# Graph layer with layer norms and a routed top-2 expert MLP

A Trainium2 kernel in raw Bass, and a series of changes to it. Each change is traced through the code, then its result is given.

The first block walks 26 rows of up to 128 nodes, each in six column groups: the tensor engine transposes adjacency blocks into `tp`, the scalar and vector engines split them into high and low parts in `adjT`, and matmuls against `hid` accumulate in `acc`. Each finished row is normalised and scored by `gate`, the vector engine picks two experts for each node and a slot in each, and Pool scatters the rows into `x_rows`, while expert weights pass through `wst` to be split as well. `slot_tables` then turns the expert counts into tables for 33 tiles of 256 slots. The second block runs those tiles: sync loads `xr` and `b2t`, the tensor engine runs `up` and `down`, the vector and scalar engines finish the result, and Pool adds it into `sums`, which is copied to `out`. Explicit semaphore counts order the engines within each block, and many buffers have two slots.

## The inputs

The reference program's inputs, by name, type and shape:

~~~text
x: float32 [3327, 256]
adj: float32 [3327, 3327]
L0_gnn_W: float32 [256]
L0_ffn_W1: float32 [8, 256, 1024]
L0_ffn_b1: float32 [8, 1024]
L0_ffn_W2: float32 [8, 1024, 256]
L0_ffn_b2: float32 [8, 256]
L0_ffn_Wg: float32 [256, 8]
L0_ffn_bg: float32 [8]
~~~

## The kernel

This version passes the check below. Parts that the changes do not touch are left out, as marked.

~~~python
import concourse.bass as bass
from concourse import mybir
from contextlib import ExitStack
f32 = mybir.dt.float32
f16 = mybir.dt.float16
bf16 = mybir.dt.bfloat16
i32 = mybir.dt.int32
u32 = mybir.dt.uint32
ALU = mybir.AluOpType
ACT = mybir.ActivationFunctionType
AX = mybir.AxisListType
P = 128
N = 3327
D = 256
H = 1024
E = 8
TOPK = 2
EPS = 1e-5
NT = (N + P - 1) // P
NP = NT * P
LAST = N - (NT - 1) * P
LAST16 = LAST // 16 * 16
KD = D // P
KH = H // P
GROUPS = [(0, 5), (5, 5), (10, 4), (14, 4), (18, 4), (22, 4)]
NG = len(GROUPS)
GW = 5 * P
NBUF = 3
AHEAD = 2
PAIRS = NT // 2
S_ADJ = 2.0 ** 6
S_HID = 2.0 ** 4
S_W = 2.0 ** 8
S_X = 2.0 ** 5
S_H = 2.0 ** 4
NH = 2
S = NH * P
TILES = (TOPK * N + E * (S - 1)) // S
LEAST = (TOPK * N + S - 1) // S
CAP = (N + S - 1) // S * S + S
SPARE = E * CAP
DUMP = SPARE + (TILES - LEAST) * S
XROWS = DUMP + TOPK
C_SLO, C_SHI, C_ELO, C_TOK, XW = D, D + 1, D + 2, D + 3, D + 4
SROWS = NP + S
def gnn_moe(nc, x, adj, gnn_w, w1, b1, w2, b2, wg, bg, out):
    ctx = ExitStack()
    with ctx:
        def sb(name, shape, dt):
            return ctx.enter_context(nc.sbuf_tensor(name, shape, dt))
        def pb(name, shape, dt=f32):
            return ctx.enter_context(nc.psum_tensor(name, shape, dt))
        def sem(name):
            return ctx.enter_context(nc.semaphore(name))
        x_rows = nc.dram_tensor("x_rows", [XROWS, XW], f32, kind="Internal").ap()
        sums = nc.dram_tensor("sums", [SROWS, D], f32, kind="Internal").ap()
# ... lines 57 to 116 left out
        XCUT = [0, 5, 10, 15, 20, NT - 1]
# ... lines 118 to 138 left out
        def need(eng, s, v):
            if not isinstance(v, int) or v > 0:
                eng.wait_ge(s, v)
        def hold(eng):
            eng.nop(nofuse=True)
        HIDDEN_BY = []
# ... lines 145 to 155 left out
        def load_rows(eng, dst, src, i, s):
            if isinstance(i, int) and i == NT - 1:
                eng.dma_start(dst[0:LAST16], src[i * P:i * P + LAST16, :]).then_inc(s, 16)
                eng.dma_start(dst[LAST16:LAST], src[i * P + LAST16:N, :]).then_inc(s, 16)
            else:
                eng.dma_start(dst, src[bass.ds(i * P, P), :]).then_inc(s, 16)
        def two(i):
            return 2 if isinstance(i, int) and i == NT - 1 else 1
        def words(region):
            return region.rearrange("p a b c -> p (a b c)").bitcast(f32)
        KB = KH // 2
        pool_f = words(hid[:, :, :, :])
        hsp = pool_f[:, 0:4096].bitcast(f16).rearrange("p (s v c n) -> p s v c n", s=2, v=2, c=KH)
        h32 = pool_f[:, 4096:5120].rearrange("p (a c n) -> p a c n", a=2, c=2)
        ysum = pool_f[:, 5120:5120 + NH * D].rearrange("p (h d) -> p h d", h=NH)
        b2t = pool_f[:, 5632:5632 + 2 * D].rearrange("p (s d) -> p s d", s=2)
        pool_t = adj_in[:, :, :].rearrange("p a b -> p (a b)")
        yrow = pool_t[:, 0:2 * NH * D].rearrange("p (s h d) -> p s h d", s=2, h=NH)
        xr = pool_t[:, 1024:1024 + 2 * NH * XW].rearrange("p (s h w) -> p s h w", s=2, h=NH)
        xT = pool_t[:, 2560:3584].bitcast(f16).rearrange("p (s v k n) -> p s v k n", s=2, v=2, k=KD)
        pool_w = wst[:, :, :].rearrange("p a b -> p (a b)")
        cmp_n = pool_w[:, 0:E * NT].rearrange("p (e k) -> p e k", e=E)
        cmp_t = pool_w[:, 512:512 + TILES * E].rearrange("p (t e) -> p t e", e=E)
        cmp_w = pool_w[:, 1024:1024 + TILES * E].rearrange("p (t e) -> p t e", e=E)
        e_raw, start_t, base_f = (pool_w[:, 1536 + 64 * i:1536 + 64 * i + TILES] for i in range(3))
        h_ps = [tp[a // 2][:, 512 * (a % 2):512 * (a % 2) + 512].rearrange("p (c n) -> p c n", c=2)
                for a in range(KB)]
        xT_ps = small[:, :].rearrange("p (k n) -> p k n", k=KD)
        b1_ps = acc[0][:, 0, 0:E * KH]
        N16 = N // 16 * 16
        KT = -(-N // S)
        thr = sb("thr", [P, KT], f32)
        one_e = sb("one_e", [P, E], f32)
        filled = sb("filled", [P, E], f32)
        cum = sb("cum", [P, E], f32)
        e_f = sb("e_f", [P, TILES], f32)
        e_i = sb("e_i", [P, TILES], i32)
        base_i = sb("base_i", [P, TILES], i32)
        padat = sb("padat", [P, E], i32)
        sexp = pool_w[:, 1792:1800].rearrange("p (s h c) -> p s h c", s=2, h=NH)
        ssum, srec, high, wd, wf, wn, wt = (
            pool_w[:, 1800 + 4 * n:1804 + 4 * n].rearrange("p (s h) -> p s h", s=2) for n in range(7))
        zi = sb("zi", [P, 2, NH], i32)
        total_done, tstep, tables, b1_done, b1_rdy, pad_st, out_st = [
            sem(s) for s in ("total_done", "tstep", "tables", "b1_done", "b1_rdy", "pad_st", "out_st")]
        xr_ld = [sem(f"xr_ld{i}") for i in range(2)]
        b2_ld = [sem(f"b2_ld{i}") for i in range(2)]
        xT_done, xT_hi, xT_lo, h_done, h32_rdy, h_hi, h_lo, y_done, ya_rdy, yb_rdy, y_rdy, z_st = [
            sem(s) for s in ("xT_done", "xT_hi", "xT_lo", "h_done", "h32_rdy", "h_hi", "h_lo", "y_done", "ya_rdy",
                             "yb_rdy", "y_rdy", "z_st")]
        sexp_rdy, ssum_rdy, srec_rdy, high_rdy, zi_rdy, wd_rdy, wf_rdy, wn_rdy, wt_rdy = [
            sem(s) for s in ("sexp_rdy", "ssum_rdy", "srec_rdy", "high_rdy", "zi_rdy", "wd_rdy", "wf_rdy",
                             "wn_rdy", "wt_rdy")]
        LOOPED = (TILES - 3) // 2
        def tiles(eng, body):
            for t in range(4):
                body(t, t % 2, t // 2)
            with eng.Fori(2, LOOPED) as q:
                for s in range(2):
                    body(2 * q + s, s, q)
            for t in range(2 * LOOPED, TILES):
                body(t, t % 2, t // 2)
        def there(t):
            return not isinstance(t, int) or 0 <= t < TILES
        with nc.Block() as block:
            @block.sync
            def _(sp):
                sp.wait_ge(tail_zero, 1)
                for n, (t0, t1) in enumerate(zip(XCUT, XCUT[1:])):
                    sp.dma_start(x_all[:, t0:t1, :],
                                 x[t0 * P:t1 * P, :].rearrange("(t p) d -> p t d", p=P)).then_inc(x_in[n], 16)
                load_rows(sp, x_all[:, NT - 1, :], x, NT - 1, x_in[-1])
                sp.dma_start(wrow[:, :], gnn_w.rearrange("(a d) -> a d", a=1).to_broadcast((P, D))) \
                    .then_inc(const_ld, 16)
                sp.dma_start(wgs[:, :, :], wg.rearrange("(k p) e -> p k e", p=P)).then_inc(const_ld, 16)
                sp.dma_start(bgs[:, :], bg.rearrange("(a e) -> a e", a=1).to_broadcast((P, E))) \
                    .then_inc(const_ld, 16)
                sp.dma_start(b1r[:, :], b1.rearrange("e (c p) -> (e c) p", p=P)).then_inc(const_ld, 16)
                def load_weights(e, u):
                    src = w1[bass.ds(e, 1), u * P:(u + 1) * P, :].rearrange("a p h -> p (a h)") if u < KD else \
                        w2[bass.ds(e, 1), (u - KD) * 4 * P:(u - KD + 1) * 4 * P, :] \
                        .rearrange("a (c p) d -> p (a c) d", p=P)
                    dst = wst[:, u % 2, :] if u < KD else wst[:, u % 2, :].rearrange("p (c d) -> p c d", c=4)
                    sp.dma_start(dst, src).then_inc(w_ld[u % 2], 16)
                def body(r, weights):
                    for s in range(2):
                        i = 2 * r + s
                        need(sp, tposed, NG * (i - 1))
                        load_rows(sp, adj_in[:, s, 0:N], adj, i, adj_ld[s])
                        if not (isinstance(i, int) and i < 2):
                            store_x1(i - 2, s)
                            sp.wait_ge(x1_st[s], 16 * r)
                            sp.wait_ge(norm2, i - 1)
                        load_rows(sp, xin[:, s, :], x, i, xin_ld[s])
                        if weights:
                            for u in (2 * s, 2 * s + 1):
                                sp.wait_ge(w_lo, 4 * r + u - 2 - 1)
                                load_weights(r - 1, u)
                def store_x1(i, s):
                    sp.wait_ge(x1b, i + 1)
                    sp.dma_start(sums[bass.ds(i * P, P), :], xin[:, s, :]).then_inc(x1_st[s], 16)
                pairs(sp, body)
                for s in range(2):
                    store_x1(NT - 2 + s, s)
                sp.wait_ge(tables, 1)
                with sp.Fori(0, E) as e:
                    r0 = sp.value_load(padat[0:1, bass.ds(e, 1)], min_val=0, max_val=SPARE - S)
                    sp.dma_start(x_rows[bass.ds(r0, S), :].rearrange("(h p) w -> p h w", p=P), padrow[:, :, :]) \
                        .then_inc(pad_st, 16)
                sp.wait_ge(pad_st, 16 * E)
                for s in range(2):
                    sp.wait_ge(x1_st[s], 16 * PAIRS)
            @block.scalar
            def _(act):
                act.wait_ge(const_set, 1)
                act.wait_ge(mv1, NT)
                nc.scalar.activation(sd_x, mv_x[:, :, 1], ACT.Sqrt, bias=epsc[:, :]).then_inc(sd1, 1)
                def norm_hidden(j):
                    act.wait_ge(shift1, 1)
                    need(act, hid_lo, j - 1)
                    nc.scalar.activation(hid32[:, j % 2, 0, :], x_all[:, 2 * j, :], ACT.Identity,
                                         bias=shift_x[:, 2 * j:2 * j + 1],
                                         scale=rstd_x[:, 2 * j:2 * j + 1]).then_inc(norm1, 1)
                def hi_hidden(j):
                    act.wait_ge(hid32_rdy, j + 1)
                    nc.scalar.activation(hid[:, 2 * j:2 * j + 2, 0, :], hid32[:, j % 2, 2:4, :], ACT.Copy,
                                         scale=S_HID).then_inc(hid_hi, 1)
                def hidden_pair(j):
                    if j < PAIRS:
                        norm_hidden(j)
                    if j:
                        hi_hidden(j - 1)
                def body(r, weights):
                    for s in range(2):
                        i = 2 * r + s
                        for g, (b0, nb) in enumerate(GROUPS):
                            n = NG * i + g
                            if isinstance(i, int) and i == 0:
                                for j in HIDDEN_BY[g]:
                                    hidden_pair(j)
                            act.wait_ge(tposed, n + 1)
                            need(act, mm_done, n - NBUF + 1)
                            nc.scalar.activation(adjT[:, g % NBUF, 0, 0:nb * P], tp[g % 2][:, 0:nb * P],
                                                 ACT.Copy, scale=S_ADJ).then_inc(adj_hi, 1)
                            if g == 2 and not (isinstance(i, int) and i == 0):
                                root(i - 1, 1 - s)
                            if g == 5 and not (isinstance(i, int) and i == 0):
                                gate_in(i - 1)
                            if weights and g in (1, 4):
                                split(r - 1, 2 * s + (g == 4))
                def root(i, s):
                    act.wait_ge(mv2, i + 1)
                    nc.scalar.activation(sd[:, :], mv[:, 1:2], ACT.Sqrt, bias=epsc[:, :]).then_inc(sd2, 1)
                def gate_in(i):
                    act.wait_ge(nT_done, i + 1)
                    need(act, gate_done, i)
                    nc.scalar.activation(x1T[:, :, :], small[:, 0:D].rearrange("p (k n) -> p k n", k=KD),
                                         ACT.Copy).then_inc(nT_rdy, 1)
                def split(e, u):
                    unit = 4 * e + u
                    act.wait_ge(w_ld[u % 2], 32 * e + 16 * (u // 2) + 16)
                    nc.scalar.activation(wst[:, u % 2, :], wst[:, u % 2, :], ACT.Copy, scale=S_W).then_inc(w_sc, 1)
                    act.wait_ge(w_sc, unit + 1)
                    dst = w1s[:, bass.ds(e, 1), 0, u, :].rearrange("p a h -> p (a h)") if u < KD else \
                        w2s[:, bass.ds(e, 1), (u - KD) * 4:(u - KD) * 4 + 4, 0, :].rearrange("p a c d -> p (a c) d")
                    src = wst[:, u % 2, :] if u < KD else wst[:, u % 2, :].rearrange("p (c d) -> p c d", c=4)
                    nc.scalar.activation(dst, src, ACT.Copy).then_inc(w_hi, 1)
                pairs(act, body)
                root(NT - 1, 1)
                gate_in(NT - 1)
            @block.gpsimd
            def _(pool):
# ... lines 328 to 337 left out
                nc.gpsimd.memset(count[:, 0, :], 0.0)
                nc.gpsimd.iota(iota_i[:, :], [[1, TILES]], base=0, channel_multiplier=0)
                nc.gpsimd.iota(tok_i[:, :], [[P, NT]], base=0, channel_multiplier=1)
                nc.gpsimd.iota(pad_i[:, :], [[P, NH]], base=NP, channel_multiplier=1).then_inc(const_set, 1)
                pool.wait_ge(const_set, 2)
                nc.gpsimd.affine_select(out=ident[:, :], in_=ident[:, :], compare_op=ALU.not_equal, fill=1.0,
# ... lines 344 to 367 left out
                pool.wait_ge(const_set, 3)
                for c in range(TILES - LEAST):
                    pool.dma_start(x_rows[SPARE + c * S:SPARE + (c + 1) * S, :].rearrange("(h p) w -> p h w", p=P),
                                   padrow[:, :, :]).then_inc(spare_st, 16)
                pool.dma_start(sums[NP:NP + S, :].rearrange("(h p) d -> p h d", p=P),
                               padrow[:, :, 0:D]).then_inc(spare_st, 16)
                pool.wait_ge(hid_lo, PAIRS)
                pool.sem_inc(w_lo, 2)
                def body(r, weights):
                    for s in range(2):
                        i = 2 * r + s
                        for u in ((2 * s, 2 * s + 1) if weights else ()):
                            e = r - 1
                            pool.wait_ge(w_hi, 4 * e + u + 1)
                            src = wst[:, u % 2, :] if u < KD else \
                                wst[:, u % 2, :].rearrange("p (c d) -> p c d", c=4)
                            if u < KD:
                                hi, lo = (w1s[:, bass.ds(e, 1), a, u, :].rearrange("p a h -> p (a h)")
                                          for a in range(2))
                            else:
                                c = (u - KD) * 4
                                hi, lo = (w2s[:, bass.ds(e, 1), c:c + 4, a, :].rearrange("p a c d -> p (a c) d")
                                          for a in range(2))
                            nc.gpsimd.tensor_tensor(lo, src, hi, ALU.subtract).then_inc(w_lo, 1)
                        if not (isinstance(i, int) and i < 2):
                            dispatch(i - 2, s)
                def dispatch(i, s):
                    pool.wait_ge(pos_rdy, i + 1)
                    for c in range(TOPK):
                        hold(pool)
                        nc.gpsimd.indirect_dma_start(
                            out=x_rows, out_offset=bass.IndirectOffsetOnAxis(ap=pos[:, s, c:c + 1].bitcast(u32), axis=0),
                            in_=row[:, s, :], in_offset=None).then_inc(sent[s], 16)
                pairs(pool, body)
                dispatch(NT - 2, 0)
                dispatch(NT - 1, 1)
                pool.wait_ge(spare_st, 16 * (TILES - LEAST + 1))
                for s in range(2):
                    pool.wait_ge(sent[s], 16 * NT)
            def lo_hidden(dve, j):
                dve.wait_ge(hid_hi, j + 1)
                nc.vector.scalar_tensor_tensor(hid[:, 2 * j:2 * j + 2, 1, :], hid32[:, j % 2, 2:4, :], S_HID,
                                               hid[:, 2 * j:2 * j + 2, 0, :], ALU.mult, ALU.subtract) \
                    .then_inc(hid_lo, 1)
            def slot_tables(dve):
                steps = [0]
                def step(ins):
                    steps[0] += 1
                    ins.then_inc(tstep, 1)
                    dve.wait_ge(tstep, steps[0])
                def over(ap, n, pattern):
                    return ap.rearrange(pattern, **{"z": 1}).to_broadcast(n)
                dve.wait_ge(w_lo, 2 + 4 * E)
                step(nc.vector.tensor_scalar(thr[:, :], iota_t[:, 0:KT], float(S), None, ALU.mult))
                step(nc.vector.memset(one_e[:, :], 1.0))
                dve.wait_ge(total_done, 1)
                nc.vector.tensor_tensor(padat[:, :], total_ps, region[:, :], ALU.add).then_inc(tables, 1)
                counts = cmp_n[:, :, 0:KT]
                step(nc.vector.tensor_tensor(counts, over(total_ps, (P, E, KT), "p (e z) -> p e z"),
                                             over(thr[:, :], (P, E, KT), "p (z k) -> p z k"), ALU.is_gt))
                step(nc.vector.tensor_reduce(filled[:, :], counts, axis=AX.X, op=ALU.add))
                step(nc.vector.tensor_tensor_scan(cum[:, :], one_e[:, :], filled[:, :], 0.0, ALU.mult, ALU.add))
                step(nc.vector.tensor_tensor(cmp_t, over(iota_t[:, :], (P, TILES, E), "p (t z) -> p t z"),
                                             over(cum[:, :], (P, TILES, E), "p (z e) -> p z e"), ALU.is_ge))
                step(nc.vector.tensor_reduce(e_raw, cmp_t, axis=AX.X, op=ALU.add))
                step(nc.vector.tensor_tensor(cmp_w, cmp_t, over(filled[:, :], (P, TILES, E), "p (z e) -> p z e"),
                                             ALU.mult))
                step(nc.vector.tensor_reduce(start_t, cmp_w, axis=AX.X, op=ALU.add))
                step(nc.vector.tensor_tensor(start_t, iota_t[:, :], start_t, ALU.subtract))
                step(nc.vector.tensor_scalar(base_f, e_raw, float(CAP), None, ALU.mult))
                step(nc.vector.scalar_tensor_tensor(base_i[:, :], start_t, float(S), base_f, ALU.mult, ALU.add))
                step(nc.vector.tensor_scalar(e_f[:, :], e_raw, float(E - 1), None, ALU.min))
                step(nc.vector.tensor_copy(e_i[:, :], e_f[:, :]))
            @block.vector
            def _(dve):
# ... lines 443 to 456 left out
                def norm_hidden(j):
                    dve.wait_ge(shift1, 1)
                    need(dve, hid_hi, j - 1)
                    t = 2 * j + 1
                    nc.vector.tensor_scalar(hid32[:, j % 2, 1, :], x_all[:, t, :], rstd_x[:, t:t + 1],
                                            shift_x[:, t:t + 1], ALU.mult, ALU.add).then_inc(norm1b, 1)
                def hidden_pair(j):
                    if j < PAIRS:
                        norm_hidden(j)
                    if j:
                        lo_hidden(dve, j - 1)
                def body(r, weights):
                    for s in range(2):
                        i = 2 * r + s
                        first = isinstance(i, int) and i == 0
                        second = isinstance(i, int) and i < 2
                        for g, (b0, nb) in enumerate(GROUPS):
                            n = NG * i + g
                            if first:
                                for j in HIDDEN_BY[g]:
                                    hidden_pair(j)
                            dve.wait_ge(adj_hi, n + 1)
                            nc.vector.scalar_tensor_tensor(adjT[:, g % NBUF, 1, 0:nb * P], tp[g % 2][:, 0:nb * P],
                                                           S_ADJ, adjT[:, g % NBUF, 0, 0:nb * P], ALU.mult,
                                                           ALU.subtract).then_inc(adj_lo, 1)
                            if g == 1 and not second:
                                choose(i - 2, s)
                            if g == 1 and not first:
                                residual(i - 1, 1 - s, r if s else r - 1)
                            if g == 3 and not first:
                                normalise(i - 1, 1 - s, r if s else r - 1)
                            if g == 4 and not second:
                                positions(i - 2, s)
# ... lines 490 to 503 left out
                def normalise(i, s, turn):
# ... lines 505 to 508 left out
                    nc.vector.tensor_scalar(row[:, s, 0:D], xin[:, s, :], mv[:, 0:1], rstd[:, :], ALU.subtract,
                                            ALU.mult).then_inc(norm2, 1)
                    nc.vector.tensor_copy(row[:, s, C_TOK:XW], tok[:, bass.ds(i, 1)]).then_inc(tok_rdy, 1)
                def choose(i, s):
                    dve.wait_ge(gate_done, i + 1)
# ... lines 514 to 541 left out
                def positions(i, s):
                    dve.wait_ge(rank_done, i + 1)
                    nc.vector.tensor_tensor(place[:, :], rank_ps, region[:, :], ALU.add).then_inc(place_rdy, 1)
                    dve.wait_ge(place_rdy, i + 1)
                    for c in range(TOPK):
                        nc.vector.scalar_tensor_tensor(junk[:, c, :], hot[:, c, :], 1.0, place[:, :], ALU.mult,
# ... lines 548 to 551 left out
                    nc.vector.tensor_tensor(pos[:, s, :], posf[:, :],
                                            dump[:, bass.ds(i, 1), :].rearrange("p a c -> p (a c)"),
                                            ALU.add).then_inc(pos_rdy, 1)
                dve.wait_ge(const_set, 3)
# ... lines 556 to 565 left out
            def _(pe):
                def turn_adj(i, s, g, r):
                    b0, nb = GROUPS[g]
                    n = NG * i + g
                    if g == 0:
                        pe.wait_ge(adj_ld[s], 16 * r + 16 * two(i))
                    need(pe, adj_lo, n - 1)
                    for b in range(nb):
                        last = nc.tensor.transpose(tp[g % 2][:, b * P:(b + 1) * P],
                                                   adj_in[:, s, (b0 + b) * P:(b0 + b + 1) * P], ident[:, :])
                    last.then_inc(tposed, 1)
                def product(i, s, g):
                    b0, nb = GROUPS[g]
                    pe.wait_ge(adj_lo, NG * i + g + 1)
                    if isinstance(i, int) and i == 0:
                        pe.wait_ge(hid_lo, (b0 + nb + 1) // 2)
                    if g == 0:
                        need(pe, x1b, i - 1)
                    for b in range(nb):
                        blk = b0 + b
                        nc.tensor.matmul(acc[s][:, :, :], adjT[:, g % NBUF, 0, b * P:(b + 1) * P],
                                         hid[:, blk, :, :], start=(blk == 0), stop=False, skip_group_check=True)
                        last = nc.tensor.matmul(acc[s][:, 1, :], adjT[:, g % NBUF, 1, b * P:(b + 1) * P],
                                                hid[:, blk, 0, :], start=False, stop=(blk == NT - 1),
                                                skip_group_check=True)
                    last.then_inc(mm_done, 1)
                def turn_norm(i, s):
                    pe.wait_ge(norm2, i + 1)
                    need(pe, nT_rdy, i)
                    for k in range(KD):
                        last = nc.tensor.transpose(small[:, k * P:(k + 1) * P], row[:, s, k * P:(k + 1) * P],
                                                   ident[:, :])
                    last.then_inc(nT_done, 1)
                def gate(i):
                    pe.wait_ge(nT_rdy, i + 1)
                    need(pe, sc_rdy, i)
                    need(pe, place_rdy, i)
                    for k in range(KD):
                        last = nc.tensor.matmul(scores_ps, x1T[:, k, :], wgs[:, k, :], start=(k == 0),
                                                stop=(k == KD - 1))
                    last.then_inc(gate_done, 1)
                def rank(i, s):
                    pe.wait_ge(both_rdy, i + 1)
                    need(pe, count_rdy, i)
                    need(pe, place_rdy, i)
                    nc.tensor.matmul(rank_ps, before[:, :], both[:, :], start=True, stop=False)
                    nc.tensor.matmul(rank_ps, ones[:, :], count[:, s, :], start=False, stop=True) \
                        .then_inc(rank_done, 1)
                def body(r, weights):
                    for s in range(2):
                        i = 2 * r + s
                        first = isinstance(i, int) and i == 0
                        final = isinstance(i, int) and i == NT - 1
                        for g in range(NG):
                            if g + AHEAD < NG:
                                turn_adj(i, s, g + AHEAD, r)
                            elif not final:
                                turn_adj(i + 1, 1 - s, g + AHEAD - NG, r + s)
                            if not first:
                                if g == 4:
                                    turn_norm(i - 1, 1 - s)
                                if g == 5:
                                    gate(i - 1)
                            if g == 3 and not (isinstance(i, int) and i < 2):
                                rank(i - 2, s)
                            product(i, s, g)
                pe.wait_ge(const_set, 3)
                pe.wait_ge(const_ld, 64)
                for g in range(AHEAD):
                    turn_adj(0, 0, g, 0)
                body(0, False)
                with pe.Fori(1, PAIRS - 1) as r:
                    body(r, False)
                body(PAIRS - 1, False)
                rank(NT - 2, 0)
                turn_norm(NT - 1, 1)
                gate(NT - 1)
                rank(NT - 1, 1)
                pe.wait_ge(place_rdy, NT)
                nc.tensor.matmul(total_ps, ones[:, :], count[:, NT % 2, :], start=True, stop=True) \
                    .then_inc(total_done, 1)
        with nc.Block() as block:
            @block.sync
            def _(sp):
                def load_b2(t, s):
                    need(sp, yb_rdy, NH * (t - 1))
                    hold(sp)
                    e = sp.value_load(e_i[0:1, bass.ds(t, 1)], min_val=0, max_val=E - 1)
                    sp.dma_start(b2t[:, s, :], b2[bass.ds(e, 1), :].to_broadcast((P, D))).then_inc(b2_ld[s], 16)
                def body(t, s, q):
                    need(sp, xT_done, t - 1)
                    need(sp, wn_rdy, t - 1)
                    need(sp, zi_rdy, t - 1)
                    r0 = sp.value_load(base_i[0:1, bass.ds(t, 1)], min_val=0, max_val=XROWS - TOPK - S)
                    sp.dma_start(xr[:, s, :, :], x_rows[bass.ds(r0, S), :].rearrange("(h p) w -> p h w", p=P)) \
                        .then_inc(xr_ld[s], 16)
                    if there(t - 1):
                        load_b2(t - 1, 1 - s)
                tiles(sp, body)
                load_b2(TILES - 1, (TILES - 1) % 2)
                sp.wait_ge(z_st, 16 * NH * TILES)
                sp.dma_start(out[0:N16, :], sums[0:N16, :]).then_inc(out_st, 16)
                sp.dma_start(out[N16:N, :], sums[N16:N, :]).then_inc(out_st, 16)
                sp.wait_ge(out_st, 32)
            @block.scalar
            def _(act):
                act.wait_ge(b1_done, 1)
                nc.scalar.activation(b1t[:, :], b1_ps, ACT.Copy, scale=S_H).then_inc(b1_rdy, 1)
                def x_hi(t, s):
                    act.wait_ge(xT_done, t + 1)
                    need(act, h_done, KB * (t - 1))
                    nc.scalar.activation(xT[:, s, 0, :, :], xT_ps, ACT.Copy, scale=S_X).then_inc(xT_hi, 1)
                def hidden_hi(t, s):
                    for a in range(KB):
                        act.wait_ge(h32_rdy, KB * t + a + 1)
                        need(act, y_done, NH * (t - 1))
                        nc.scalar.activation(hsp[:, s, 0, 2 * a:2 * a + 2, :], h32[:, a % 2, :, :], ACT.Relu) \
                            .then_inc(h_hi, 1)
                def exps(t, s, q):
                    act.wait_ge(xr_ld[s], 16 * (q + 1))
                    need(act, srec_rdy, t - 1)
                    nc.scalar.activation(sexp[:, s, :, :], xr[:, s, :, C_SLO:C_SHI + 1], ACT.Exp) \
                        .then_inc(sexp_rdy, 1)
                def weigh(t, s):
                    for h in range(NH):
                        act.wait_ge(yb_rdy, NH * t + h + 1)
                        act.wait_ge(wt_rdy, t + 1)
                        need(act, z_st, 16 * (NH * (t - 2) + h + 1))
                        nc.scalar.activation(yrow[:, s, h, :], ysum[:, h, :], ACT.Copy, scale=wt[:, s, h:h + 1]) \
                            .then_inc(y_rdy, 1)
                def body(t, s, q):
                    if there(t - 1):
                        weigh(t - 1, 1 - s)
                    if there(t + 2):
                        x_hi(t + 2, s)
                    if there(t + 1):
                        hidden_hi(t + 1, 1 - s)
                        exps(t + 1, 1 - s, q + s)
                x_hi(0, 0)
                x_hi(1, 1)
                exps(0, 0, 0)
                hidden_hi(0, 0)
                tiles(act, body)
                weigh(TILES - 1, (TILES - 1) % 2)
            @block.gpsimd
            def _(pool):
                def gate_weights(t, s, q):
                    pool.wait_ge(xr_ld[s], 16 * (q + 1))
                    need(pool, z_st, 16 * NH * (t - 1))
                    hold(pool)
                    nc.gpsimd.tensor_copy(zi[:, s, :], xr[:, s, :, C_TOK]).then_inc(zi_rdy, 1)
                    pool.wait_ge(sexp_rdy, t + 1)
                    nc.gpsimd.tensor_tensor(wd[:, s, :], sexp[:, s, :, 1], sexp[:, s, :, 0], ALU.subtract) \
                        .then_inc(wd_rdy, 1)
                    nc.gpsimd.tensor_tensor(ssum[:, s, :], sexp[:, s, :, 1], sexp[:, s, :, 0], ALU.add) \
                        .then_inc(ssum_rdy, 1)
                    pool.wait_ge(wd_rdy, t + 1)
                    pool.wait_ge(high_rdy, t + 1)
                    nc.gpsimd.tensor_tensor(wf[:, s, :], wd[:, s, :], high[:, s, :], ALU.mult).then_inc(wf_rdy, 1)
                    pool.wait_ge(wf_rdy, t + 1)
                    need(pool, wt_rdy, t - 1)
                    nc.gpsimd.tensor_tensor(wn[:, s, :], wf[:, s, :], sexp[:, s, :, 0], ALU.add).then_inc(wn_rdy, 1)
                def scatter(t, s):
                    for h in range(NH):
                        pool.wait_ge(y_rdy, NH * t + h + 1)
                        need(pool, z_st, 16 * (NH * t + h))
                        hold(pool)
                        nc.gpsimd.indirect_dma_start(
                            out=sums, out_offset=bass.IndirectOffsetOnAxis(ap=zi[:, s, h:h + 1].bitcast(u32), axis=0),
                            in_=yrow[:, s, h, :], in_offset=None, compute_op=ALU.add).then_inc(z_st, 16)
                def body(t, s, q):
                    if there(t - 1):
                        scatter(t - 1, 1 - s)
                    if there(t + 1):
                        gate_weights(t + 1, 1 - s, q + s)
                gate_weights(0, 0, 0)
                tiles(pool, body)
                scatter(TILES - 1, (TILES - 1) % 2)
            @block.vector
            def _(dve):
                def x_lo(t, s):
                    dve.wait_ge(xT_hi, t + 1)
                    nc.vector.scalar_tensor_tensor(xT[:, s, 1, :, :], xT_ps, S_X, xT[:, s, 0, :, :], ALU.mult,
                                                   ALU.subtract).then_inc(xT_lo, 1)
                def which(t, s, q):
                    dve.wait_ge(xr_ld[s], 16 * (q + 1))
                    need(dve, wf_rdy, t - 1)
                    nc.vector.tensor_scalar(high[:, s, :], xr[:, s, :, C_ELO], e_f[:, bass.ds(t, 1)], None,
                                            ALU.is_lt).then_inc(high_rdy, 1)
                def hidden(t, s):
                    e = dve.value_load(e_i[0:1, bass.ds(t, 1)], min_val=0, max_val=E - 1)
                    def bias(a):
                        dve.wait_ge(h_done, KB * t + a + 1)
                        need(dve, h_lo, KB * t + a - 1)
                        nc.vector.scalar_tensor_tensor(
                            h32[:, a % 2, :, :], h_ps[a], S_H / (S_X * S_W),
                            b1t[:, bass.ds(e * KH + 2 * a, 2)].rearrange("p (c z) -> p c z", z=1)
                            .to_broadcast((P, 2, S)), ALU.mult, ALU.add).then_inc(h32_rdy, 1)
                    def low(a):
                        dve.wait_ge(h_hi, KB * t + a + 1)
                        nc.vector.scalar_tensor_tensor(
                            hsp[:, s, 1, 2 * a:2 * a + 2, :], h32[:, a % 2, :, :], 0.0,
                            hsp[:, s, 0, 2 * a:2 * a + 2, :], ALU.max, ALU.subtract).then_inc(h_lo, 1)
# ... lines 769 to 773 left out
                def weights(t, s):
                    dve.wait_ge(ssum_rdy, t + 1)
                    nc.vector.reciprocal(srec[:, s, :], ssum[:, s, :]).then_inc(srec_rdy, 1)
                    dve.wait_ge(srec_rdy, t + 1)
                    dve.wait_ge(wn_rdy, t + 1)
                    need(dve, y_rdy, NH * (t - 1))
                    nc.vector.tensor_tensor(wt[:, s, :], wn[:, s, :], srec[:, s, :], ALU.mult).then_inc(wt_rdy, 1)
                def result(t, s, q):
                    dve.wait_ge(b2_ld[s], 16 * (q + 1))
                    for h in range(NH):
                        dve.wait_ge(y_done, NH * t + h + 1)
                        need(dve, y_rdy, NH * (t - 1) + h + 1)
                        nc.vector.scalar_tensor_tensor(ysum[:, h, :], acc[h][:, 0, :], 1.0 / (S_H * S_W),
                                                       b2t[:, s, :], ALU.mult, ALU.add).then_inc(ya_rdy, 1)
                        dve.wait_ge(ya_rdy, NH * t + h + 1)
                        nc.vector.scalar_tensor_tensor(ysum[:, h, :], acc[h][:, 1, :], 1.0 / (S_H * S_W),
                                                       ysum[:, h, :], ALU.mult, ALU.add).then_inc(yb_rdy, 1)
                def body(t, s, q):
                    if there(t - 1):
                        result(t - 1, 1 - s, q + s - 1)
                        weights(t - 1, 1 - s)
                    if there(t + 2):
                        x_lo(t + 2, s)
                    if there(t + 1):
                        which(t + 1, 1 - s, q + s)
                        hidden(t + 1, 1 - s)
# ... lines 800 to 808 left out
            @block.tensor
            def _(pe):
                nc.tensor.transpose(b1_ps, b1r[:, :], ident[0:E * KH, 0:E * KH]).then_inc(b1_done, 1)
                def turn(t, s, q):
                    pe.wait_ge(xr_ld[s], 16 * (q + 1))
                    need(pe, xT_lo, t)
                    for k in range(KD):
                        for h in range(NH):
                            last = nc.tensor.transpose(xT_ps[:, k, h * P:(h + 1) * P],
                                                       xr[:, s, h, k * P:(k + 1) * P], ident[:, :])
                    last.then_inc(xT_done, 1)
                def up(t, s):
                    e = pe.value_load(e_i[0:1, bass.ds(t, 1)], min_val=0, max_val=E - 1)
                    pe.wait_ge(xT_lo, t + 1)
                    for c in range(KH):
                        if c % 2 == 0:
                            need(pe, h32_rdy, KB * (t - 1) + c // 2 + 1)
                        for k in range(KD):
                            for n, (wv, xv) in enumerate(((0, 0), (0, 1), (1, 0))):
                                w = w1s[:, bass.ds(e, 1), wv, k, c * P:(c + 1) * P].rearrange("p a n -> p (a n)")
                                last = nc.tensor.matmul(h_ps[c // 2][:, c % 2, :], w, xT[:, s, xv, k, :],
                                                        start=(k == 0 and n == 0), stop=(k == KD - 1 and n == 2))
                        if c % 2:
                            last.then_inc(h_done, 1)
                def down(t, s):
                    e = pe.value_load(e_i[0:1, bass.ds(t, 1)], min_val=0, max_val=E - 1)
                    for c in range(KH):
                        if c % 2 == 0:
                            pe.wait_ge(h_lo, KB * t + c // 2 + 1)
                        w = w2s[:, bass.ds(e, 1), c, :, :].rearrange("p a v d -> p (a v) d")
                        for h in range(NH):
                            if c == 0:
                                need(pe, yb_rdy, NH * (t - 1) + h + 1)
                            at = slice(h * P, (h + 1) * P)
                            nc.tensor.matmul(acc[h][:, :, :], hsp[:, s, 0, c, at], w, start=(c == 0), stop=False,
                                             skip_group_check=True)
                            last = nc.tensor.matmul(acc[h][:, 1, :], hsp[:, s, 1, c, at], w[:, 0, :], start=False,
                                                    stop=(c == KH - 1), skip_group_check=True)
                            if c == KH - 1:
                                last.then_inc(y_done, 1)
                def body(t, s, q):
                    if there(t + 2):
                        turn(t + 2, s, q + 1)
                    if there(t + 1):
                        up(t + 1, 1 - s)
                    down(t, s)
                turn(0, 0, 0)
                turn(1, 1, 0)
                pe.wait_ge(b1_rdy, 1)
                up(0, 0)
                tiles(pe, body)
_INS = ["x", "adj", "L0_gnn_W", "L0_ffn_W1", "L0_ffn_b1", "L0_ffn_W2", "L0_ffn_b2", "L0_ffn_Wg", "L0_ffn_bg"]
_OUTS = [((N, D), "float32")]
def kernel(**inputs):
# ... lines 863 to 868 left out
    for name in _INS:
        a = _np.ascontiguousarray(inputs[name])
        arrays[f"in_{name}_dram"] = a
        args.append(nc.dram_tensor(f"in_{name}_dram", a.shape, _mybir.dt.from_np(a.dtype), kind="ExternalInput").ap())
    for i, (shape, dtype) in enumerate(_OUTS):
        dt = _mybir.dt.from_np(_np.dtype(dtype))
        args.append(nc.dram_tensor(f"out_{i}_dram", shape, dt, kind="ExternalOutput").ap())
# ... lines 876 to 879 left out
~~~

## The check

Each version is built for the chip and then run in the instruction-level simulator with its race detector on. The run must end, and the outputs must be finite and agree with the reference within bounds. A version can fail by a data race (a PSUM bank conflict among them), a semaphore race, a deadlock, NaN or inf, wrong values, a read of memory that it has not written, or a refusal by the build. The simulator fills memory that was never written with NaN and refuses most reads of bytes that still belong to an earlier tile.

## Change 1, to the kernel above

~~~diff
--- before.py
+++ after.py
@@ -659,10 +659,10 @@
                     r0 = sp.value_load(base_i[0:1, bass.ds(t, 1)], min_val=0, max_val=XROWS - TOPK - S)
                     sp.dma_start(xr[:, s, :, :], x_rows[bass.ds(r0, S), :].rearrange("(h p) w -> p h w", p=P)) \
                         .then_inc(xr_ld[s], 16)
-                    if there(t - 1):
-                        load_b2(t - 1, 1 - s)
+                    need(sp, yb_rdy, NH * (t - 1))
+                    e = sp.value_load(e_i[0:1, bass.ds(t, 1)], min_val=0, max_val=E - 1)
+                    sp.dma_start(b2t[:, s, :], b2[bass.ds(e, 1), :].to_broadcast((P, D))).then_inc(b2_ld[s], 16)
                 tiles(sp, body)
-                load_b2(TILES - 1, (TILES - 1) % 2)
                 sp.wait_ge(z_st, 16 * NH * TILES)
                 sp.dma_start(out[0:N16, :], sums[0:N16, :]).then_inc(out_st, 16)
                 sp.dma_start(out[N16:N, :], sums[N16:N, :]).then_inc(out_st, 16)
~~~

The `b2t` load for each tile moves into that tile's own pass of the sync `body`, directly after its `xr` load, and both calls of `load_b2`, with its `hold`, go away. Two things are to be checked: whether the `yb_rdy` wait covers the last read of the `b2t` slot being overwritten, and whether the later `xr` loads queued behind that wait can always be reached without a cycle through `turn` and `result`.

Pass t writes `b2t[:, s, :]` with s = t % 2, so it replaces the bias of tile t - 2. In `result` that slot is read by the operation that increments `ya_rdy`, once for each of NH = 2 halves, and the one that increments `yb_rdy` follows `dve.wait_ge(ya_rdy, NH * t + h + 1)`. Tile t - 2 therefore brings `yb_rdy` to 2(t - 1) only after both reads. That is the value `need(sp, yb_rdy, NH * (t - 1))` asks for. Passes 0 and 1 ask for -2 and 0, and their slots have no earlier tile.

When sync stands at that wait, the `xr` loads of tiles 0 to t are already issued. The wait needs `result(t - 2)`, hence `down(t - 2)`. The tensor engine puts `turn(t)` and `up(t - 1)` ahead of it; the vector engine puts `x_lo(t)` and `hidden(t - 1)` ahead of `result(t - 2)`. These need `xr` through tile t, and `b2_ld` for tile t - 2 comes from an earlier pass. `turn(t + 1)` stands behind `down(t - 2)`, so no circle closes.

Verdict: it passes the check.

Result: the version passed the check.

## Change 2, to the kernel above

~~~diff
--- before.py
+++ after.py
@@ -417,7 +417,6 @@
                     dve.wait_ge(tstep, steps[0])
                 def over(ap, n, pattern):
                     return ap.rearrange(pattern, **{"z": 1}).to_broadcast(n)
-                dve.wait_ge(w_lo, 2 + 4 * E)
                 step(nc.vector.tensor_scalar(thr[:, :], iota_t[:, 0:KT], float(S), None, ALU.mult))
                 step(nc.vector.memset(one_e[:, :], 1.0))
                 dve.wait_ge(total_done, 1)
~~~

`slot_tables` no longer waits on `w_lo` before it starts, so the vector engine's table steps follow only their remaining waits. Two things are to be checked: whether every Pool read of `wst` in the weight split is ordered before the first write of `cmp_n`, and whether the same holds for the second half of `wst`, where `cmp_w`, `e_raw`, `start_t` and `base_f` lie.

The weight split has 32 units, n = 4 * e + u. Sync loads unit n after `sp.wait_ge(w_lo, 4 * r + u - 2 - 1)`, which is n + 1; with 2 from `pool.sem_inc(w_lo, 2)`, units 0 to n - 2 are subtracted. The last load, n = 31, covers units 0 to 29. Units 30 and 31 raise `w_lo` to 33 and 34, beyond that wait. For unit 30 Pool reads `wst[:, 0, :]`, columns 0 to 1023, and `counts` writes part of `cmp_n`, within columns 0 to 207. `slot_tables` now waits only for `tstep` and `total_done`. Dispatch DMAs queued behind unit 30 prove nothing: the Trainium skill's GPSIMD page says a Pool instruction's completion gates waits on its own semaphore, not the next instruction. So `counts` overwrites `wst` with no order against that read. Rows 17 and 25 lie far apart in time, but distance is not an order.

Unit 31 reads columns 1024 to 2047, where `cmp_w`, `e_raw`, `start_t` and `base_f` lie. That half is equally open, but `counts` is written before any of them.

Verdict: it fails with a data race.

Result: the version failed with a data race.

~~~text
RaceCondition: Single-core race (core 0)
WRITE(wst) without proper synchronization with prior op READ(wst) which is Pool instruction #110, but this WRITE is only synchronized with Pool instructions through #107.
Prior Instruction I-953 :  PL TensorTensor out=[dt.float16@w2s_set:R[Pool_tmp_960][[32768, 128], [512, 4], [1, 256]]] in=[dt.float32@wst_set:[[2048, 128], [1, 1024]], dt.float16@w2s_set:R[Pool_tmp_954][[32768, 128], [512, 4], [1, 256]]] op=AluOpType.subtract  update:S[w_lo]++1
Current Instruction I-1986 : DVE TensorTensor out=[dt.float32@wst_set:[[2048, 128], [26, 8], [1, 13]]] in=[dt.float32@gate_ps_set+256:[[512, 128], [1, 8], [0, 13]], dt.float32@thr_set:[[13, 128], [0, 8], [1, 13]]] op=AluOpType.is_gt  update:S[tstep]++1
~~~

## Change 3, to the kernel above

~~~diff
--- before.py
+++ after.py
@@ -203,6 +203,7 @@
         xT_done, xT_hi, xT_lo, h_done, h32_rdy, h_hi, h_lo, y_done, ya_rdy, yb_rdy, y_rdy, z_st = [
             sem(s) for s in ("xT_done", "xT_hi", "xT_lo", "h_done", "h32_rdy", "h_hi", "h_lo", "y_done", "ya_rdy",
                              "yb_rdy", "y_rdy", "z_st")]
+        meta_rdy = sem("meta_rdy")
         sexp_rdy, ssum_rdy, srec_rdy, high_rdy, zi_rdy, wd_rdy, wf_rdy, wn_rdy, wt_rdy = [
             sem(s) for s in ("sexp_rdy", "ssum_rdy", "srec_rdy", "high_rdy", "zi_rdy", "wd_rdy", "wf_rdy",
                              "wn_rdy", "wt_rdy")]
@@ -297,7 +298,7 @@
                             need(act, mm_done, n - NBUF + 1)
                             nc.scalar.activation(adjT[:, g % NBUF, 0, 0:nb * P], tp[g % 2][:, 0:nb * P],
                                                  ACT.Copy, scale=S_ADJ).then_inc(adj_hi, 1)
-                            if g == 2 and not (isinstance(i, int) and i == 0):
+                            if g == 3 and not (isinstance(i, int) and i == 0):
                                 root(i - 1, 1 - s)
                             if g == 5 and not (isinstance(i, int) and i == 0):
                                 gate_in(i - 1)
~~~

The scalar engine's in-loop `root` call moves from group 2 to group 3, after that group's `adj_hi` copy, and a semaphore `meta_rdy` is declared without a use. Two things are to be checked: whether `normalise` in group 3 can always obtain its `sd2` count without a circular wait, and whether `mv` and `sd` keep the values of row `i - 1` until their last readers finish.

In row i the vector engine reaches `normalise(i - 1)` after group 3's `adj_lo` operation, which needs `adj_hi` 6i + 4. The scalar engine issues that copy before `root(i - 1)`. The copy needs `tposed` 6i + 4, whose `turn_adj` asks for `adj_lo` 6i + 2, and `mm_done` 6i + 1; both go back to groups 0 and 1. `root(i - 1)` then waits for `mv2` = i, raised by vector work in group 1's `residual(i - 1)`, ahead of the `sd2` wait. Nothing on that path needs `sd2` = i, so no circle forms. `meta_rdy` adds no wait.

`mv` is next rewritten for row i, in the following row, behind `normalise(i - 1)` on the vector engine's FIFO. `normalise(i - 1)` holds `sd2` = i, so `root`'s read of `mv[:, 1:2]` is finished. `sd` is rewritten by `root(i)`. Ahead of it the scalar engine ran `gate_in(i - 1)`, which waits for `nT_done` = i; `turn_norm(i - 1)` behind that waits for `norm2` = i, raised by the operation that reads `mv[:, 0:1]` and `rstd`. Both values survive their readers.

Verdict: it passes the check.

Result: the version passed the check.
